# A change to a kernel

A Trainium2 kernel in raw Bass. Each change is traced through the code before it is run; then its result is given, and at the end why.

## The inputs

From the reference program:

~~~python
kernel_name = 'mk_decoder_postln_d1_seqx_r4_ea8e71'
~~~

The reference program's inputs, by name, type and shape:

~~~text
x: float32 [32, 256, 256]
ctx_1024: float32 [32, 256, 256]
mask_Bx1x1xS2_ik0: int32 [32, 1, 1, 256]
L0_attn_wq: float32 [256, 256]
L0_attn_wk: float32 [256, 256]
L0_attn_wv: float32 [256, 256]
L0_xattn_Wq: float32 [256, 256]
L0_xattn_bq: float32 [256]
L0_xattn_Wk: float32 [256, 256]
L0_xattn_bk: float32 [256]
L0_xattn_Wv: float32 [256, 256]
L0_xattn_bv: float32 [256]
L0_xattn_Wo: float32 [256, 256]
L0_xattn_bo: float32 [256]
L0_ffn_router_w: float32 [256, 8]
L0_ffn_router_b: float32 [8]
L0_ffn_w1: float32 [8, 256, 1024]
L0_ffn_b1: float32 [8, 1024]
L0_ffn_w2: float32 [8, 1024, 256]
L0_ffn_b2: float32 [8, 256]
~~~

## The kernel

This version passes the check below. Parts that the changes do not touch are left out, as marked.

~~~python
import functools
from contextlib import ExitStack
import numpy as np
import concourse.bass as bass
from concourse import mybir
F32 = mybir.dt.float32
BF16 = mybir.dt.bfloat16
U32 = mybir.dt.uint32
I32 = mybir.dt.int32
ALU = mybir.AluOpType
ACT = mybir.ActivationFunctionType
AX = mybir.AxisListType
P = 128
D = 256
H = 16
R = D // H
S = 256
T2 = S // P
# ... lines 19 to 22 left out
SCALE = 1.0 / 4.0
MASK_VALUE = -1.0e9 / SCALE
# ... lines 25 to 27 left out
DUOS = H // 2
S_BANKS, W_BANKS = 2, 4
SELF, CROSS = 0, 1
Q, K = 0, 1
E = 8
# ... lines 33 to 35 left out
TOKENS = 32 * S
CAP = -(-32 * S * 5 // (E * 4))
ROWS = E * CAP
# ... lines 39 to 42 left out
HALF = CHUNK // 2
# ... lines 44 to 52 left out
        self.sem, self.per = sem, per
    def count(self, b, k=None):
        return b * self.per + (self.per if k is None else k)
    def due(self, b, k=None):
        value = self.count(b, k)
        return not isinstance(value, int) or value > 0
# ... lines 59 to 63 left out
        self.sums = nc.dram_tensor("sums_dram", (TOKENS + SPARE * P, D), F32).ap()
# ... lines 65 to 77 left out
def attend(nc, first_weights, x_rows, x_cols, ctx_cols, mask_cols, w_self, w_cross, biases, tables, router, x2_out,
           slots, logits, NB):
    ctx = ExitStack()
    DRAMS.make(nc)
    with ctx:
        def sb(name, shape, dt=F32):
            return ctx.enter_context(nc.sbuf_tensor(name, shape, dt))
        def steps(name, per):
            return Steps(ctx.enter_context(nc.semaphore(name)), per)
        def both(name, per_self, per_cross=None):
            return [steps(name + "_self", per_self), steps(name + "_cross", per_cross or per_self)]
# ... lines 89 to 104 left out
        src = [sb("xT", [P, KD, S]), sb("ctxT", [P, KD, S])]
# ... lines 106 to 110 left out
        stack = [sb(f"stack{t}", [P, 2, GROUPS_OF_4, S]) for t in (SELF, CROSS)]
# ... lines 112 to 114 left out
        prob = sb("prob", [P, H, 2 * S])
        outT = [sb(f"outT{t}", [P, 4, S]) for t in (SELF, CROSS)]
# ... lines 117 to 119 left out
        stats = sb("stats", [P, T2, 6])
# ... lines 121 to 126 left out
        x1T = sb("x1T", [P, KD, S])
        att2 = sb("att2", [P, T2, D])
        attT = sb("attT", [P, KD, S])
# ... lines 130 to 132 left out
        x2T = sb("x2T", [P, KD, S])
        fill = sb("fill", [P, SPARE, ROW])
        send = sb("send", [P, 2, TOP, T2, ROW])
        lg = sb("lg", [P, T2, E])
        best = sb("best", [P, T2, E])
        which = sb("which", [P, T2, E], U32)
        below = sb("below", [P, T2, E])
        grown = sb("grown", [P, T2, E])
        total = sb("total", [P, T2])
        share = sb("share", [P, T2])
        gate = sb("gate", [P, TOP, T2])
        pick = sb("pick", [P, TOP, T2, E])
        chosen = sb("chosen", [P, T2, E], BF16)
        base = sb("base", [P, TOP, T2])
        carry = sb("carry", [P, E])
        pos = sb("pos", [P, T2, E])
        at_pos = sb("at_pos", [P, TOP, T2, E])
        own = sb("own", [P, TOP, T2])
        slot_f = sb("slot_f", [P, TOP, T2])
        beyond = sb("beyond", [P, TOP, T2])
        slot_u = sb("slot_u", [P, TOP, T2], U32)
        token = sb("token", [P, T2])
        expert = sb("expert", [P, E])
        count_i = sb("count_i", [P, SPARE], I32)
        token_i = sb("token_i", [P, T2], I32)
        expert_i = sb("expert_i", [P, E], I32)
        upto_f = sb("upto_f", [P, P])
        upto = sb("upto_b", [P, P], BF16)
        ones_b = sb("ones_b", [P, P], BF16)
        spin = sb("spin", [P, 512], BF16)
        ps_s = ctx.enter_context(nc.psum_tensor("ps_s", [P, S_BANKS, T2, S], F32))
        ps_e = ctx.enter_context(nc.psum_tensor("ps_e", [P, 2, T2, S], F32))
        ps_w = ctx.enter_context(nc.psum_tensor("ps_w", [P, W_BANKS, 512], F32))
        load_first = steps("load_first", 4 * 16)
        load_w = steps("load_w", 12 * 16)
        src_in = both("src_in", 16)
        res_in = steps("res_in", 16)
        max_in = both("max_in", 2 * 4 * 16)
        x2_sent = steps("x2_sent", 16)
        consts = steps("consts", 2)
        filled = steps("filled", 7)
        masks = steps("masks", 4)
        zeroed = steps("zeroed", 2)
        tables_made = steps("tables_made", 6)
        top = steps("top", 5)
        grew = steps("grew", 1)
        shared = steps("shared", 2)
        chose = steps("chose", 4)
        count_mm = steps("count_mm", 1)
        count_ev = steps("count_ev", 2)
        slotted = steps("slotted", 8)
        owned = steps("owned", 1)
        rows_sent = steps("rows_sent", TOP)
        gone = steps("gone", 16 * TOP * T2)
        slots_zero = ctx.enter_context(nc.semaphore("slots_zero"))
        spin_made = ctx.enter_context(nc.semaphore("spin_made"))
        v_mm = both("v_mm", 1)
        v_ev = both("v_ev", 1)
        qk_mm = both("qk_mm", 2)
        qk_ev = both("qk_ev", 6, 2)
        pad = both("pad", 2, 5)
        tr_mm = both("tr_mm", 4)
        tr_ev = both("tr_ev", 4)
        s_mm = both("s_mm", DUOS)
        s_max = both("s_max", H)
        neg_mm = both("neg_mm", 2)
        neg_ev = both("neg_ev", 2)
        e_mm = both("e_mm", DUOS)
        e_exp = both("e_exp", H)
        pv_mm = both("pv_mm", 2)
        pv_ev = both("pv_ev", 2)
        o_mm = both("o_mm", 2)
        ln = both("ln", 12, 11)
        ln_r = both("ln_r", 2)
        col_mm = both("col_mm", 1)
        col_ev = both("col_ev", 1)
        proj_mm = steps("proj_mm", 1)
        x1b_made = steps("x1b_made", 1)
        x2T_mm = steps("x2T_mm", 1)
        x2T_ev = steps("x2T_ev", 1)
        r_mm = steps("r_mm", 1)
        r_ev = steps("r_ev", 1)
        fences = {e: ctx.enter_context(nc.semaphore("fence_" + e)) for e in ("pool", "dve")}
        def slots_of(emit, eng):
            def step(i):
                emit(i, SELF, CROSS, i, i - 2)
                emit(i, CROSS, SELF, i - 1, i)
            for i in range(NB + 3):
                step(i)
        def there(b):
            return not isinstance(b, int) or 0 <= b < NB
        def score_tile(X, bX, Y, bY, m):
            return ps_e if m % 2 == 1 and not there(bY) else ps_s
        def shift_tile(X, bX, Y, bY, m):
            return ps_s if m % 2 == 1 and not there(bX) else ps_e
# ... lines 228 to 232 left out
        def max_columns(X, p):
            g, j = divmod(p, HG)
            return smax[X][:, :].rearrange("p (f j g t) -> p f j g t", f=2, j=HG, g=2)[:, g // 2, j:j + 2, g % 2, :]
        at = [dict(out_rows=1, project=(2, 3, 5, 5), x2_columns=3, columns=4, stack_k=6, route=6,
                   stack_q=7, values=(7, 7)),
              dict(out_rows=1, project=(2, 2, 3, 3), columns=5, count=5, stack_k=5, project_out=6,
                   stack_q=6, values=(7, 7))]
        MAX1, STACK_K1, STACK_Q1, MAX0 = 1, 1, 2, 5
        uses = []
        for X, Y, oX, oY in ((SELF, CROSS, 0, -2), (CROSS, SELF, -1, 0)):
            a = at[X]
            for m in range(DUOS):
                if m == 0:
                    uses.append(("pv", X, 1, oX - 1))
                elif m == DUOS // 2:
# ... lines 248 to 278 left out
        def bank(name, T, k=0):
# ... lines 280 to 290 left out
        block = ctx.enter_context(nc.Block())
# ... lines 292 to 302 left out
        def _(sp):
# ... lines 304 to 327 left out
            def store_x2(b):
# ... lines 329 to 331 left out
                sp.dma_start(DRAMS.sums[bass.ds(b * S, S), :].rearrange("(t p) d -> p t d", p=P),
# ... lines 333 to 361 left out
            sp.wait_ge(slots_zero, (E + 1) * 16)
        @block.tensor
        def _(pe):
            pe.wait_ge(spin_made, 1)
            def keep_warm(n):
                for _ in range(n):
                    nc.tensor.matmul(ps_s[:, 0, :, :].rearrange("p t s -> p (t s)"), spin[:, 0:P], spin[:, :],
# ... lines 369 to 375 left out
            def take_bank(name, T, b, k=0):
                n = bank(name, T, k)
                if n in held:
                    steps_of, at_b, at_k = held[n]
                    pe.wait_ge(steps_of.sem, steps_of.count(at_b, at_k))
                held[n] = reader(name, T, b, k)
            def values(X, b, t):
# ... lines 383 to 388 left out
                for k in range(KD):
                    mm = nc.tensor.matmul(work("values", X)[:, t * D:(t + 1) * D], src[X][:, k, t * P:(t + 1) * P],
                                          wv[X][:, k, :], start=(k == 0), stop=(k == KD - 1))
                if t == T2 - 1:
                    mm.then_inc(v_mm[X].sem, 1)
            def project(Y, b, n):
                half, piece = divmod(n, 2)
# ... lines 396 to 400 left out
                if Y == SELF:
                    mm = nc.tensor.matmul(out, src[SELF][:, piece, half * P:(half + 1) * P], wqk[SELF][:, piece, :],
                                          start=(piece == 0), stop=(piece == KD - 1))
                else:
                    part, left = ((K, src[CROSS]), (Q, x1T))[half]
                    if n == 2:
                        pe.wait_ge(col_ev[SELF].sem, col_ev[SELF].count(b))
                    for k in range(KD):
                        mm = nc.tensor.matmul(out[:, piece * D:(piece + 1) * D], left[:, k, piece * P:(piece + 1) * P],
                                              wqk[CROSS][:, k, part * D:(part + 1) * D],
                                              start=(k == 0), stop=(k == KD - 1))
                if piece == 1:
                    mm.then_inc(qk_mm[Y].sem, 1)
            def make_stack(name, Y, b, half):
                part = K if name == "stack_k" else Q
                if Y == CROSS and part == Q:
                    pe.wait_ge(qk_ev[CROSS].sem, qk_ev[CROSS].count(b))
                else:
                    pe.wait_ge(pad[Y].sem, pad[Y].count(b))
                take_bank(name, Y, b, half)
                for gg in range(2):
                    g = 2 * half + gg
                    for t in range(T2):
                        mm = nc.tensor.transpose(work(name, Y, half)[:, gg * S + t * P:gg * S + (t + 1) * P],
                                                 padded[Y][:, t, part, HG * g:HG * g + HG, :]
                                                 .rearrange("p h r -> p (h r)"), ident[:, :])
                mm.then_inc(tr_mm[Y].sem, 1)
            def strip(h, rows):
                return slice(STRIP * (h % HG), STRIP * (h % HG) + rows)
            tile_reader = {}
            def take_tile(tile, steps_of, b, m):
                if tile.name in tile_reader:
                    reads, at_b, at_k = tile_reader[tile.name]
                    pe.wait_ge(reads.sem, reads.count(at_b, at_k))
                tile_reader[tile.name] = (steps_of, b, 2 * m + 2)
            def duo(X, bX, Y, bY, m):
                if there(bX):
                    if m % 4 == 0:
                        pe.wait_ge(tr_ev[X].sem, tr_ev[X].count(bX, m // 2 + 2))
                    scores = score_tile(X, bX, Y, bY, m)
                    take_tile(scores, s_max[X], bX, m)
                if there(bY):
                    if m % 4 == 0:
                        pe.wait_ge(max_in[Y].sem, max_in[Y].count(bY, 64 + 16 * m))
                    shifted = shift_tile(X, bX, Y, bY, m)
                    take_tile(shifted, e_exp[Y], bY, m)
                for t in range(T2):
                    if there(bX):
                        for p in (2 * m, 2 * m + 1):
                            rows = strip(p, SCORE_ROWS)
                            mm = nc.tensor.matmul(scores[:, p % 2, t, :],
                                                  stack[X][rows, Q, p // HG, t * P:(t + 1) * P],
                                                  stack[X][rows, K, p // HG, :], start=True, stop=True)
                        if t == T2 - 1:
                            mm.then_inc(s_mm[X].sem, 1)
                    if there(bY):
                        for p in (2 * m, 2 * m + 1):
                            h = shifted_head(p)
                            rows = strip(h, SHIFT_ROWS)
                            mm = nc.tensor.matmul(shifted[:, p % 2, t, :],
                                                  stack[Y][rows, K, h // HG, t * P:(t + 1) * P],
                                                  stack[Y][rows, Q, h // HG, :], start=True, stop=True)
                        if t == T2 - 1:
                            mm.then_inc(e_mm[Y].sem, 1)
            def with_values(Y, b, half):
                pe.wait_ge(e_exp[Y].sem, e_exp[Y].count(b, H // 2 * (half + 1)))
                if half == 0:
                    pe.wait_ge(v_ev[Y].sem, v_ev[Y].count(b))
                take_bank("pv", Y, b, half)
                for gg in range(2):
                    for t in range(T2):
                        for j in range(HG):
                            h = HG * (2 * half + gg) + j
                            mm = nc.tensor.matmul(work("pv", Y, half)[32 * j:32 * j + 32, gg * S:(gg + 1) * S],
                                                  val[Y][:, t, h, :], prob[:, h, t * S:(t + 1) * S],
                                                  start=(t == 0), stop=(t == T2 - 1))
                mm.then_inc(pv_mm[Y].sem, 1)
            def out_rows(X, b, t):
                pe.wait_ge(pv_ev[X].sem, pv_ev[X].count(b))
                take_bank("out_rows", X, b, t)
                for g in range(4):
                    mm = nc.tensor.transpose(work("out_rows", X, t)[:, g * P:(g + 1) * P], outT[X][:, g, t * P:(t + 1) * P], ident[:, :])
                mm.then_inc(o_mm[X].sem, 1)
            def columns(X, b):
                pe.wait_ge(ln[X].sem, ln[X].count(b, 12 if X == SELF else 4))
                take_bank("columns", X, b)
                rows = x1 if X == SELF else att2
                for k in range(KD):
                    for t in range(T2):
                        mm = nc.tensor.transpose(work("columns", X)[:, k * S + t * P:k * S + (t + 1) * P],
                                                 rows[:, t, k * P:(k + 1) * P], ident[:, :])
                mm.then_inc(col_mm[X].sem, 1)
            def project_out(b):
                pe.wait_ge(col_ev[CROSS].sem, col_ev[CROSS].count(b))
                take_bank("project_out", CROSS, b)
                for t in range(T2):
                    for k in range(KD):
                        mm = nc.tensor.matmul(work("project_out", CROSS)[:, t * D:(t + 1) * D],
                                              attT[:, k, t * P:(t + 1) * P], wo[:, k, :],
                                              start=(k == 0), stop=(k == KD - 1))
                mm.then_inc(proj_mm.sem, 1)
            def x2_columns(b):
                pe.wait_ge(ln[CROSS].sem, ln[CROSS].count(b))
                take_bank("x2_columns", CROSS, b)
                for k in range(KD):
                    for t in range(T2):
                        mm = nc.tensor.transpose(work("x2_columns", CROSS)[:, k * S + t * P:k * S + (t + 1) * P],
                                                 x2[:, t, k * P:(k + 1) * P], ident[:, :])
                mm.then_inc(x2T_mm.sem, 1)
            def route(b):
                pe.wait_ge(x2T_ev.sem, x2T_ev.count(b))
                take_bank("route", CROSS, b)
                for t in range(T2):
                    for k in range(KD):
                        mm = nc.tensor.matmul(work("route", CROSS)[:, t * 8:(t + 1) * 8], x2T[:, k, t * P:(t + 1) * P],
                                              rw[:, k, :], start=(k == 0), stop=(k == KD - 1))
                mm.then_inc(r_mm.sem, 1)
            def count(b):
                if b == 0:
                    pe.wait_ge(tables_made.sem, tables_made.count(0))
                pe.wait_ge(chose.sem, chose.count(b, 3))
                take_bank("count", CROSS, b)
                out = work("count", CROSS)
                nc.tensor.matmul(out[:, 0:E], upto[:, :], chosen[:, 0, :], start=True, stop=True)
                nc.tensor.matmul(out[:, E:2 * E], upto[:, :], chosen[:, 1, :], start=True, stop=False)
                nc.tensor.matmul(out[:, E:2 * E], ones_b[:, :], chosen[:, 0, :], start=False, stop=True)
                nc.tensor.matmul(out[:, 2 * E:3 * E], ones_b[:, :], chosen[:, 0, :], start=True, stop=False)
                nc.tensor.matmul(out[:, 2 * E:3 * E], ones_b[:, :], chosen[:, 1, :], start=False, stop=True)\
                  .then_inc(count_mm.sem, 1)
            def max_rows(X, b, half):
                pe.wait_ge(s_max[X].sem, s_max[X].count(b, H // 2 * (half + 1)))
# ... lines 532 to 534 left out
            def emit(i, X, Y, bX, bY):
                a = at[X]
                for m in range(DUOS):
# ... lines 538 to 540 left out
                    elif m == DUOS // 2 and there(bY):
# ... lines 542 to 571 left out
                        if there(bX) and m == a["values"][t]:
                            values(X, bX, t)
                    if (i, X, m) in spins:
                        pe.wait_ge(s_max[CROSS].sem, s_max[CROSS].count(last))
                        pe.wait_ge(e_exp[CROSS].sem, e_exp[CROSS].count(last))
                        keep_warm(spins[i, X, m])
            for n in range(4):
                project(SELF, 0, n)
            pe.wait_ge(consts.sem, consts.count(0))
            make_stack("stack_k", SELF, 0, 0)
            make_stack("stack_q", SELF, 0, 0)
            slots_of(emit, pe)
        @block.scalar
        def _(act):
            def empty_rows(n):
                act.wait_ge(zeroed.sem, zeroed.count(0))
                if n < E:
                    act.dma_start(DRAMS.slots[n * SPARE * P:(n + 1) * SPARE * P, :]
                                  .rearrange("(k p) d -> p k d", p=P), fill[:, :, :]).then_inc(slots_zero, 16)
                else:
                    act.dma_start(DRAMS.sums[TOKENS:TOKENS + SPARE * P, :].rearrange("(k p) d -> p k d", p=P),
                                  fill[:, :, 0:D]).then_inc(slots_zero, 16)
            def stack_columns(name, Y, b, half):
                part = K if name == "stack_k" else Q
                act.wait_ge(tr_mm[Y].sem, tr_mm[Y].count(b, 2 * half + (1 if part == K else 2)))
                if part == K and e_mm[Y].due(b - 1, 4 * half + 4):
                    act.wait_ge(e_mm[Y].sem, e_mm[Y].count(b - 1, 4 * half + 4))
                nc.scalar.copy(stack[Y][:, part, 2 * half:2 * half + 2, :],
                               work(name, Y, half).rearrange("p (g s) -> p g s", g=2)).then_inc(tr_ev[Y].sem, 1)
            def exponentials(Y, b, m, shifted):
                act.wait_ge(e_mm[Y].sem, e_mm[Y].count(b, m + 1))
                if m % 4 == 0:
                    half = m // 4
                    if pv_mm[1 - Y].due(before(Y, b)):
                        act.wait_ge(pv_mm[1 - Y].sem, pv_mm[1 - Y].count(before(Y, b), half + 1))
                    if pv_mm[Y].due(b - 1):
                        act.wait_ge(pv_mm[Y].sem, pv_mm[Y].count(b - 1, half + 1))
                h = shifted_head(2 * m)
                nc.scalar.activation(prob[:, h:h + 2, :].rearrange("p h s -> p (h s)"),
                                     shifted[:, :, :, :].rearrange("p h t s -> p (h t s)"),
                                     ACT.Exp, scale=SCALE).then_inc(e_exp[Y].sem, 2)
            def out_columns(Y, b, half):
                act.wait_ge(pv_mm[Y].sem, pv_mm[Y].count(b, half + 1))
                if half == 0:
                    if o_mm[Y].due(b - 1):
                        act.wait_ge(o_mm[Y].sem, o_mm[Y].count(b - 1))
                nc.scalar.copy(outT[Y][:, 2 * half:2 * half + 2, :],
                               work("pv", Y, half).rearrange("p (g s) -> p g s", g=2)).then_inc(pv_ev[Y].sem, 1)
            def max_rows(X, b, half):
                act.wait_ge(neg_mm[X].sem, neg_mm[X].count(b, half + 1))
                if max_in[X].due(b - 1):
                    act.wait_ge(max_in[X].sem, max_in[X].count(b - 1))
                nc.scalar.copy(nrows[X][half][:, :], work("max_rows", X, half)[0:H, 0:P]).then_inc(neg_ev[X].sem, 1)
            def columns(X, b):
                act.wait_ge(col_mm[X].sem, col_mm[X].count(b))
                if X == SELF:
                    if qk_mm[CROSS].due(b - 1):
                        act.wait_ge(qk_mm[CROSS].sem, qk_mm[CROSS].count(b - 1))
                else:
                    if proj_mm.due(b - 1):
                        act.wait_ge(proj_mm.sem, proj_mm.count(b - 1))
                nc.scalar.copy((x1T if X == SELF else attT)[:, :, :],
                               work("columns", X).rearrange("p (k s) -> p k s", k=KD)).then_inc(col_ev[X].sem, 1)
            def x2_columns(b):
                act.wait_ge(x2T_mm.sem, x2T_mm.count(b))
                if r_mm.due(b - 1):
                    act.wait_ge(r_mm.sem, r_mm.count(b - 1))
                nc.scalar.copy(x2T[:, :, :], work("x2_columns", CROSS).rearrange("p (k s) -> p k s", k=KD)).then_inc(x2T_ev.sem, 1)
            def gates(b):
                act.wait_ge(top.sem, top.count(b))
                if chose.due(b - 1):
                    act.wait_ge(chose.sem, chose.count(b - 1))
                nc.scalar.activation(grown[:, :, :], below[:, :, :], ACT.Exp).then_inc(grew.sem, 1)
            def rows_to_send(b):
                act.wait_ge(ln[CROSS].sem, ln[CROSS].count(b))
                if gone.due(b - 2):
                    act.wait_ge(gone.sem, gone.count(b - 2))
                for c in range(TOP):
                    nc.scalar.copy(send[:, b % 2, c, :, 0:D], x2[:, :, :]).then_inc(rows_sent.sem, 1)
            def emit(i, X, Y, bX, bY):
                a = at[X]
                for m in range(DUOS):
                    n = (2 * i + X - 1) * DUOS + m
                    if 0 <= n <= E:
                        empty_rows(n)
                    if there(bY):
                        exponentials(Y, bY, m, shift_tile(X, bX, Y, bY, m))
                    if m == 0 and there(bX - 1):
                        out_columns(X, bX - 1, 1)
                    elif m == DUOS // 2 and there(bY):
                        out_columns(Y, bY, 0)
                    if there(bY) and m == MAX1:
                        max_rows(Y, bY, 1)
                    if there(bX) and m == STACK_K1:
                        stack_columns("stack_k", X, bX, 1)
                    if there(bX) and m == STACK_Q1:
                        stack_columns("stack_q", X, bX, 1)
                    if there(i - 3) and m == a.get("x2_columns"):
                        x2_columns(i - 3)
                    if there(bX - 1) and m == a["columns"]:
                        columns(X, bX - 1)
                    if there(bX) and m == MAX0:
                        max_rows(X, bX, 0)
                    if there(i - 3) and X == SELF and m == 5:
                        rows_to_send(i - 3)
                    if there(i - 3) and X == CROSS and m == 1:
                        gates(i - 3)
                    if there(bY + 1) and m == a["stack_k"]:
                        stack_columns("stack_k", Y, bY + 1, 0)
                    if there(bY + 1) and m == a["stack_q"]:
                        stack_columns("stack_q", Y, bY + 1, 0)
            stack_columns("stack_k", SELF, 0, 0)
            stack_columns("stack_q", SELF, 0, 0)
            slots_of(emit, act)
        @block.vector
        def _(dve):
            nc.vector.memset(spin[:, :], 1.0).then_inc(spin_made, 1)
            def masks_of_all():
                dve.wait_ge(load_w.sem, load_w.count(0))
                nc.vector.tensor_copy(mask_f[:, :], mask_i[:, :]).then_inc(masks.sem, 1)
                dve.wait_ge(masks.sem, masks.count(0, 1))
                nc.vector.tensor_scalar(hidden_f[:, :], mask_f[:, :], 0.0, None, ALU.is_equal).then_inc(masks.sem, 1)
                dve.wait_ge(masks.sem, masks.count(0, 2))
                by_tile = hidden_f[:, :].rearrange("p (b t) -> p b t", t=T2)
                nc.vector.tensor_scalar(mask_all[:, :, :, 0], by_tile, -1.0, 1.0, ALU.mult, ALU.add).then_inc(masks.sem, 1)
                nc.vector.tensor_scalar(mask_all[:, :, :, 1], by_tile, MASK_VALUE, None, ALU.mult).then_inc(masks.sem, 1)
            nc.vector.memset(padded[SELF][:, :, :, :, :], 0.0).then_inc(consts.sem, 1)
            dve.wait_ge(consts.sem, consts.count(0, 1))
            for t in range(T2):
                nc.vector.memset(padded[SELF][:, t, Q, :, MASK_ROW], 1.0)
                last = nc.vector.memset(padded[SELF][:, t, K, :, MAX_ROW], -1.0)
            last.then_inc(consts.sem, 1)
            dve.wait_ge(load_first.sem, load_first.count(0))
            def maxima(X, b, p, scores):
                dve.wait_ge(s_mm[X].sem, s_mm[X].count(b, p // 2 + 1))
                if p % (H // 2) == 0:
                    if neg_mm[X].due(b - 1, p // (H // 2) + 1):
                        dve.wait_ge(neg_mm[X].sem, neg_mm[X].count(b - 1, p // (H // 2) + 1))
                nc.vector.tensor_reduce(max_columns(X, p), scores[:, :, :, :], AX.X, ALU.max)\
                  .then_inc(s_max[X].sem, 2)
            def values(X, b):
                dve.wait_ge(v_mm[X].sem, v_mm[X].count(b))
                if pv_mm[X].due(b - 1):
                    dve.wait_ge(pv_mm[X].sem, pv_mm[X].count(b - 1))
                rows = work("values", X).rearrange("p (t h r) -> p t h r", t=T2, h=H)
                if X == SELF:
                    nc.vector.tensor_copy(val[X][:, :, :, 0:R], rows).then_inc(v_ev[X].sem, 1)
                else:
                    bias = bias_v[:, :].rearrange("p (h r) -> p h r", h=H).unsqueeze(1).to_broadcast([P, T2, H, R])
                    nc.vector.tensor_tensor(val[X][:, :, :, 0:R], rows, bias, ALU.add).then_inc(v_ev[X].sem, 1)
            def cross_part(b, half):
                part = (K, Q)[half]
                dve.wait_ge(qk_mm[CROSS].sem, qk_mm[CROSS].count(b, half + 1))
                rows = work("project", CROSS, half).rearrange("p (t h r) -> p t h r", t=T2, h=H)
                bias = bias_qk[:, part * D:(part + 1) * D].rearrange("p (h r) -> p h r", h=H).unsqueeze(1)\
                    .to_broadcast([P, T2, H, R])
                if part == K:
                    if pad[CROSS].due(b - 1):
                        dve.wait_ge(pad[CROSS].sem, pad[CROSS].count(b - 1))
                    out = keys[:, :, :].rearrange("p t (h r) -> p t h r", h=H)
                else:
                    if tr_mm[CROSS].due(b - 1):
                        dve.wait_ge(tr_mm[CROSS].sem, tr_mm[CROSS].count(b - 1))
                    out = padded[CROSS][:, :, Q, :, 0:R]
                nc.vector.tensor_tensor(out, rows, bias, ALU.add).then_inc(qk_ev[CROSS].sem, 1)
# ... lines 737 to 750 left out
            def mean_and_variance(X, b, done, rows, st):
                s = ln[X]
                dve.wait_ge(s.sem, s.count(b, done))
                for t in range(T2):
                    nc.vector.bn_stats(st[:, t, :], rows[:, t, :]).then_inc(s.sem, 1)
                dve.wait_ge(s.sem, s.count(b, done + 2))
                dve.sem_inc(fences["dve"])
                for t in range(T2):
                    nc.vector.bn_aggr(mv[X][:, t, :], st[:, t, :]).then_inc(s.sem, 1)
            def normalise(X, b, rows, out):
                s = ln[X]
                dve.wait_ge(ln_r[X].sem, ln_r[X].count(b))
                for t in range(T2):
                    nc.vector.tensor_scalar(out[:, t, :], rows[:, t, :], mv[X][:, t, 0:1], rstd[X][:, t:t + 1],
                                            ALU.subtract, ALU.mult).then_inc(s.sem, 1)
            def divide(X, b, t):
                s, dst = ln[X], (att, att2)[X]
                dve.wait_ge(o_mm[X].sem, o_mm[X].count(b, t + 1))
                heads = work("out_rows", X, t).rearrange("p (h r) -> p h r", h=H)
                if t == 0:
                    if col_mm[X].due(b - 1):
                        dve.wait_ge(col_mm[X].sem, col_mm[X].count(b - 1))
                    if s.due(b - 1):
                        dve.wait_ge(s.sem, s.count(b - 1))
                    if ln[1 - X].due(before(X, b)):
                        dve.wait_ge(ln[1 - X].sem, ln[1 - X].count(before(X, b), 4))
                nc.vector.reciprocal(rden[:, t, :], heads[:, :, R]).then_inc(s.sem, 1)
                dve.wait_ge(s.sem, s.count(b, 2 * t + 1))
                nc.vector.tensor_tensor(dst[:, t, :].rearrange("p (h r) -> p h r", h=H), heads[:, :, 0:R],
                                        rden[:, t, :].unsqueeze(2).to_broadcast([P, H, R]), ALU.mult)\
                  .then_inc(s.sem, 1)
            def first_norm(b):
                dve.wait_ge(res_in.sem, res_in.count(b))
                dve.wait_ge(ln[SELF].sem, ln[SELF].count(b, 4))
                for t in range(T2):
                    nc.vector.tensor_tensor(y[:, t, :], att[:, t, :], x_res[:, t, :], ALU.add).then_inc(ln[SELF].sem, 1)
                mean_and_variance(SELF, b, 6, y, stats)
            def first_normed(b):
                if col_mm[SELF].due(b - 1):
                    dve.wait_ge(col_mm[SELF].sem, col_mm[SELF].count(b - 1))
                if x1b_made.due(b - 1):
                    dve.wait_ge(x1b_made.sem, x1b_made.count(b - 1))
                normalise(SELF, b, y, x1)
            def second_norm(b):
                dve.wait_ge(proj_mm.sem, proj_mm.count(b))
                dve.wait_ge(x1b_made.sem, x1b_made.count(b))
                nc.vector.tensor_tensor(y2[:, :, :].rearrange("p t d -> p (t d)"), work("project_out", CROSS),
                                        x1b[:, :, :].rearrange("p t d -> p (t d)"), ALU.add).then_inc(ln[CROSS].sem, 1)
                mean_and_variance(CROSS, b, 5, y2, stats2)
            def second_normed(b):
                if x2_sent.due(b - 1):
                    dve.wait_ge(x2_sent.sem, x2_sent.count(b - 1))
                if x2T_mm.due(b - 1):
                    dve.wait_ge(x2T_mm.sem, x2T_mm.count(b - 1))
                if rows_sent.due(b - 1):
                    dve.wait_ge(rows_sent.sem, rows_sent.count(b - 1))
                normalise(CROSS, b, y2, x2)
            def routing_logits(b):
                dve.wait_ge(r_mm.sem, r_mm.count(b))
                if chose.due(b - 1):
                    dve.wait_ge(chose.sem, chose.count(b - 1))
                nc.vector.tensor_tensor(lg[:, :, :], work("route", CROSS)[:, 0:T2 * E].rearrange("p (t e) -> p t e", e=E),
                                        rb[:, :].unsqueeze(1).to_broadcast([P, T2, E]), ALU.add).then_inc(r_ev.sem, 1)
# ... lines 814 to 821 left out
                nc.vector.tensor_tensor(below[:, :, :], best[:, :, :], best[:, :, 0:1].to_broadcast([P, T2, E]),
                                        ALU.subtract).then_inc(top.sem, 1)
            def shares(b):
# ... lines 825 to 827 left out
                nc.vector.tensor_reduce(total[:, :], grown[:, :, :], AX.X, ALU.add).then_inc(shared.sem, 1)
                dve.wait_ge(shared.sem, shared.count(b, 1))
                nc.vector.reciprocal(share[:, :], total[:, :]).then_inc(shared.sem, 1)
            def choose(b):
# ... lines 832 to 838 left out
                nc.vector.tensor_tensor(pick[:, :, :, :].rearrange("p c t e -> p t c e"),
                                        expert[:, :].unsqueeze(1).unsqueeze(1).to_broadcast([P, T2, TOP, E]),
                                        which[:, :, 0:TOP].unsqueeze(3).to_broadcast([P, T2, TOP, E]), ALU.is_equal)\
# ... lines 842 to 850 left out
            def positions(b):
                dve.wait_ge(count_mm.sem, count_mm.count(b))
                if slotted.due(b - 1):
                    dve.wait_ge(slotted.sem, slotted.count(b - 1))
                    dve.wait_ge(count_ev.sem, count_ev.count(b - 1))
                ps = work("count", CROSS)
                nc.vector.scalar_tensor_tensor(pos[:, :, :], ps[:, 0:T2 * E].rearrange("p (t e) -> p t e", e=E), -1.0,
                                               carry[:, :].unsqueeze(1).to_broadcast([P, T2, E]), ALU.add, ALU.add)\
                  .then_inc(count_ev.sem, 1)
                dve.wait_ge(count_ev.sem, count_ev.count(b, 1))
                nc.vector.tensor_tensor(carry[:, :], carry[:, :], ps[:, T2 * E:(T2 + 1) * E], ALU.add)\
                  .then_inc(count_ev.sem, 1)
            def own_positions(b):
                dve.wait_ge(slotted.sem, slotted.count(b, 1))
                nc.vector.tensor_reduce(own[:, :, :], at_pos[:, :, :, :], AX.X, ALU.add).then_inc(owned.sem, 1)
            def emit(i, X, Y, bX, bY):
                for p in range(H):
                    if i == 0 and X == SELF and p == 5:
                        masks_of_all()
                        dve.wait_ge(filled.sem, filled.count(0))
                    if there(bX) and p % 2 == 0:
                        maxima(X, bX, p, score_tile(X, bX, Y, bY, p // 2))
                    if X == SELF:
                        if there(i - 3) and p == 1:
                            second_normed(i - 3)
                        if there(bX - 1) and p == 3:
                            divide(SELF, bX - 1, 0)
                            divide(SELF, bX - 1, 1)
                        if there(bX - 1) and p == 5:
                            first_norm(bX - 1)
                        if there(bX - 1) and p == 7:
                            first_normed(bX - 1)
                        if there(bY + 1) and p == 9:
                            cross_part(bY + 1, 0)
                        if there(bY + 1) and p == 11:
                            cross_part(bY + 1, 1)
                        if there(bX) and p == 15:
                            values(SELF, bX)
                    else:
                        if there(i - 3) and p == 1:
                            routing_logits(i - 3)
                        if there(bX - 1) and p == 3:
                            divide(CROSS, bX - 1, 0)
                            divide(CROSS, bX - 1, 1)
                        if there(bY + 1) and p == 5:
                            turn(bY + 1, 0)
                        if there(bY + 1) and p == 7:
                            turn(bY + 1, 1)
                        if there(i - 3) and p == 9:
                            shares(i - 3)
                            choose(i - 3)
                        if there(i - 3) and p == 13:
                            positions(i - 3)
                        if there(bX - 1) and p == 13:
                            second_norm(bX - 1)
# ... lines 906 to 913 left out
        def _(pool):
# ... lines 915 to 924 left out
            def masked_keys(b):
# ... lines 926 to 933 left out
                for t in range(T2):
                    nc.gpsimd.tensor_copy(padded[CROSS][:, t, K, :, MASK_ROW],
# ... lines 936 to 938 left out
                for t in range(T2):
                    nc.gpsimd.tensor_scalar(padded[CROSS][:, t, K, :, 0:R], by_head(keys, t), mask_now[:, t, 0:1],
# ... lines 941 to 955 left out
            def tables_for_routing():
# ... lines 957 to 959 left out
                nc.gpsimd.iota(expert_i[:, :], [[1, E]], base=0, channel_multiplier=0)
# ... lines 961 to 988 left out
            def place(b):
# ... lines 990 to 993 left out
                nc.gpsimd.tensor_scalar(token[:, :], token[:, :], float(S), None, ALU.add).then_inc(s.sem, 1)
# ... lines 995 to 1005 left out
            def scatter(b):
                pool.wait_ge(slotted.sem, slotted.count(b))
                pool.wait_ge(rows_sent.sem, rows_sent.count(b))
                pool.wait_ge(slots_zero, (E + 1) * 16)
# ... lines 1010 to 1035 left out
            def other_constants():
# ... lines 1037 to 1040 left out
                for t in range(T2):
                    nc.gpsimd.memset(padded[CROSS][:, t, Q, :, MASK_ROW], 1.0)
                    last = nc.gpsimd.memset(padded[CROSS][:, t, K, :, MAX_ROW], -1.0)
# ... lines 1044 to 1064 left out
        self.sems, self.per = sems, per
    def count(self, q, parity):
        return q * (self.per // 2) + (self.per - parity * (self.per // 2))
    def due(self, q):
        return not isinstance(q, int) or q >= 0
def dispatch(nc, x2_dram, slots, slot_s):
    return
class ExpertWeights:
    def __init__(self, nc, ctx, ident_dram, w1, b1, w2, b2):
        def sb(name, shape):
            return ctx.enter_context(nc.sbuf_tensor(name, shape, F32))
# ... lines 1076 to 1081 left out
        self.id_in = ctx.enter_context(nc.semaphore("m_id"))
        self.come = Turns([ctx.enter_context(nc.semaphore("w_in0")), ctx.enter_context(nc.semaphore("w_in1"))], 64)
# ... lines 1084 to 1098 left out
def combine(nc, x2_dram, results, slot_g, weight, out):
    slots, results, *of_experts = ASKED.of_experts
    with ExitStack() as ctx:
        weights = ExpertWeights(nc, ctx, *of_experts)
# ... lines 1103 to 1107 left out
        run_experts(nc, ctx, weights, out)
def run_experts(nc, ctx, weights, out):
    per_expert = CAP // CHUNK
    def sb(name, shape, dt=F32):
        return ctx.enter_context(nc.sbuf_tensor(name, shape, dt))
    def sem(name):
        return ctx.enter_context(nc.semaphore(name))
# ... lines 1115 to 1122 left out
    ps_t = ctx.enter_context(nc.psum_tensor("m_ps_t", [P, 2, 512], F32))
    ps_h = ctx.enter_context(nc.psum_tensor("m_ps_h", [P, 4, 512], F32))
    ps_o = ctx.enter_context(nc.psum_tensor("m_ps_o", [P, 2, 512], F32))
# ... lines 1126 to 1154 left out
    block = ctx.enter_context(nc.Block())
# ... lines 1156 to 1215 left out
    def _(pe):
        pe.wait_ge(id_in, 16)
        def to_columns(q, u, c):
# ... lines 1219 to 1224 left out
            for k in range(KD):
                mm = nc.tensor.transpose(ps_t[:, c % 2, k * P:(k + 1) * P], rows[:, u, c, k * P:(k + 1) * P],
                                         ident[:, :])
            mm.then_inc(t_mm.sem, 1)
        def hidden(q, u, pe_, e):
# ... lines 1230 to 1232 left out
            for m in range(FT):
                for half in range(2):
# ... lines 1235 to 1240 left out
                    for k in range(KD):
                        mm = nc.tensor.matmul(ps_h[:, n % 4, 0:HALF], w1_sb[:, pe_, k, m * P:(m + 1) * P],
                                              cols[:, u, k, half * HALF:(half + 1) * HALF],
                                              start=(k == 0), stop=(k == KD - 1))
                    mm.then_inc(h_mm.sem, 1)
                if 0 <= m - 2 < CT and q + 1 < CHUNKS:
                    to_columns(q + 1, 1 - u, m - 2)
        def output(q, pe_):
            for c in range(CT):
# ... lines 1250 to 1254 left out
                for k in range(FT):
                    if c == 0:
                        pe.wait_ge(h_ev.sem, h_ev.count(q, 2 * k + 2))
                    mm = nc.tensor.matmul(ps_o[:, c % 2, 0:D], hid[:, k, c * P:(c + 1) * P], w2_sb[:, pe_, k, :],
                                          start=(k == 0), stop=(k == FT - 1))
                mm.then_inc(o_mm.sem, 1)
# ... lines 1261 to 1267 left out
    def _(act):
# ... lines 1269 to 1280 left out
        for q in range(GROUPS):
            act.wait_ge(inv.sem, inv.count(q))
            for g in range(GT):
                nc.scalar.activation(out_tile[:, q, g, :], out_tile[:, q, g, :], ACT.Identity, bias=shift[:, q, g:g + 1],
                                     scale=rstd[:, q, g:g + 1]).then_inc(normed.sem, 1)
# ... lines 1286 to 1323 left out
def rope_tables():
    inverse = (1.0 / 10000.0 ** (np.arange(0, R, 2, dtype=np.float32) / np.float32(R))).astype(np.float32)
    angle = np.outer(np.arange(S, dtype=np.float32), inverse).astype(np.float32)
    return np.cos(angle), np.sin(angle)
def program(nc, a, out):
    NB = 32
    x2_dram = nc.dram_tensor("x2_dram", (NB, S, D), F32).ap()
# ... lines 1331 to 1333 left out
    with ExitStack() as ctx:
        slot_s = ctx.enter_context(nc.sbuf_tensor("slot_s", [P, TOP, TILES], U32))
        slot_g = ctx.enter_context(nc.sbuf_tensor("slot_g", [P, TOP, TILES], U32))
        weight = ctx.enter_context(nc.sbuf_tensor("weight", [P, TOP, TILES], F32))
        logits = ctx.enter_context(nc.sbuf_tensor("logits", [P, NB, T2, E], F32))
# ... lines 1339 to 1347 left out
def kernel(**inputs):
# ... lines 1349 to 1355 left out
    arrays = {
# ... lines 1357 to 1373 left out
        "b1": array("L0_ffn_b1").reshape(E, FT, P).transpose(0, 2, 1),
# ... lines 1375 to 1380 left out
        "rank": np.arange(E, 0, -1).astype(np.float32),
        "first_slot": (np.arange(E) * CAP).astype(np.float32),
# ... lines 1383 to 1389 left out
    out = nc.dram_tensor("out_0", (32, S, D), F32, kind="ExternalOutput").ap()
# ... lines 1391 to 1393 left out
~~~

## The check

Each version is built for the chip and then run in the instruction-level simulator with its race detector on. The run must end, and the outputs must be finite and agree with the reference within bounds. A version can fail by a data race, a semaphore race, a deadlock, NaN or inf, wrong values, a read of memory that it has not written, or a refusal by the build. The simulator fills memory that was never written with NaN and refuses most reads of bytes that still belong to an earlier tile.

## Change 1, to the kernel above

~~~diff
--- before.py
+++ after.py
@@ -160,8 +160,8 @@
         upto = sb("upto_b", [P, P], BF16)
         ones_b = sb("ones_b", [P, P], BF16)
         spin = sb("spin", [P, 512], BF16)
-        ps_s = ctx.enter_context(nc.psum_tensor("ps_s", [P, S_BANKS, T2, S], F32))
-        ps_e = ctx.enter_context(nc.psum_tensor("ps_e", [P, 2, T2, S], F32))
+        ps_s = ctx.enter_context(nc.psum_tensor("ps_s", [P, T2, 2, S], F32))
+        ps_e = ctx.enter_context(nc.psum_tensor("ps_e", [P, T2, 2, S], F32))
         ps_w = ctx.enter_context(nc.psum_tensor("ps_w", [P, W_BANKS, 512], F32))
         load_first = steps("load_first", 4 * 16)
         load_w = steps("load_w", 12 * 16)
@@ -193,11 +193,11 @@
         pad = both("pad", 2, 5)
         tr_mm = both("tr_mm", 4)
         tr_ev = both("tr_ev", 4)
-        s_mm = both("s_mm", DUOS)
+        s_mm = both("s_mm", T2 * DUOS)
         s_max = both("s_max", H)
         neg_mm = both("neg_mm", 2)
         neg_ev = both("neg_ev", 2)
-        e_mm = both("e_mm", DUOS)
+        e_mm = both("e_mm", T2 * DUOS)
         e_exp = both("e_exp", H)
         pv_mm = both("pv_mm", 2)
         pv_ev = both("pv_ev", 2)
@@ -428,40 +428,40 @@
             def strip(h, rows):
                 return slice(STRIP * (h % HG), STRIP * (h % HG) + rows)
             tile_reader = {}
-            def take_tile(tile, steps_of, b, m):
-                if tile.name in tile_reader:
-                    reads, at_b, at_k = tile_reader[tile.name]
+            def take_tile(tile, t, steps_of, b, m):
+                if (tile.name, t) in tile_reader:
+                    reads, at_b, at_k = tile_reader[tile.name, t]
                     pe.wait_ge(reads.sem, reads.count(at_b, at_k))
-                tile_reader[tile.name] = (steps_of, b, 2 * m + 2)
+                tile_reader[tile.name, t] = (steps_of, b, T2 * m + t + 1)
             def duo(X, bX, Y, bY, m):
                 if there(bX):
                     if m % 4 == 0:
                         pe.wait_ge(tr_ev[X].sem, tr_ev[X].count(bX, m // 2 + 2))
                     scores = score_tile(X, bX, Y, bY, m)
-                    take_tile(scores, s_max[X], bX, m)
                 if there(bY):
                     if m % 4 == 0:
                         pe.wait_ge(max_in[Y].sem, max_in[Y].count(bY, 64 + 16 * m))
                     shifted = shift_tile(X, bX, Y, bY, m)
-                    take_tile(shifted, e_exp[Y], bY, m)
-                for t in range(T2):
+                for t in range(T2):
+                    if there(bX):
+                        take_tile(scores, t, s_max[X], bX, m)
+                    if there(bY):
+                        take_tile(shifted, t, e_exp[Y], bY, m)
                     if there(bX):
                         for p in (2 * m, 2 * m + 1):
                             rows = strip(p, SCORE_ROWS)
-                            mm = nc.tensor.matmul(scores[:, p % 2, t, :],
+                            mm = nc.tensor.matmul(scores[:, t, p % 2, :],
                                                   stack[X][rows, Q, p // HG, t * P:(t + 1) * P],
                                                   stack[X][rows, K, p // HG, :], start=True, stop=True)
-                        if t == T2 - 1:
-                            mm.then_inc(s_mm[X].sem, 1)
+                        mm.then_inc(s_mm[X].sem, 1)
                     if there(bY):
                         for p in (2 * m, 2 * m + 1):
                             h = shifted_head(p)
                             rows = strip(h, SHIFT_ROWS)
-                            mm = nc.tensor.matmul(shifted[:, p % 2, t, :],
+                            mm = nc.tensor.matmul(shifted[:, t, p % 2, :],
                                                   stack[Y][rows, K, h // HG, t * P:(t + 1) * P],
                                                   stack[Y][rows, Q, h // HG, :], start=True, stop=True)
-                        if t == T2 - 1:
-                            mm.then_inc(e_mm[Y].sem, 1)
+                        mm.then_inc(e_mm[Y].sem, 1)
             def with_values(Y, b, half):
                 pe.wait_ge(e_exp[Y].sem, e_exp[Y].count(b, H // 2 * (half + 1)))
                 if half == 0:
@@ -594,12 +594,11 @@
             def stack_columns(name, Y, b, half):
                 part = K if name == "stack_k" else Q
                 act.wait_ge(tr_mm[Y].sem, tr_mm[Y].count(b, 2 * half + (1 if part == K else 2)))
-                if part == K and e_mm[Y].due(b - 1, 4 * half + 4):
-                    act.wait_ge(e_mm[Y].sem, e_mm[Y].count(b - 1, 4 * half + 4))
+                if part == K and e_mm[Y].due(b - 1, T2 * (4 * half + 4)):
+                    act.wait_ge(e_mm[Y].sem, e_mm[Y].count(b - 1, T2 * (4 * half + 4)))
                 nc.scalar.copy(stack[Y][:, part, 2 * half:2 * half + 2, :],
                                work(name, Y, half).rearrange("p (g s) -> p g s", g=2)).then_inc(tr_ev[Y].sem, 1)
             def exponentials(Y, b, m, shifted):
-                act.wait_ge(e_mm[Y].sem, e_mm[Y].count(b, m + 1))
                 if m % 4 == 0:
                     half = m // 4
                     if pv_mm[1 - Y].due(before(Y, b)):
@@ -607,9 +606,10 @@
                     if pv_mm[Y].due(b - 1):
                         act.wait_ge(pv_mm[Y].sem, pv_mm[Y].count(b - 1, half + 1))
                 h = shifted_head(2 * m)
-                nc.scalar.activation(prob[:, h:h + 2, :].rearrange("p h s -> p (h s)"),
-                                     shifted[:, :, :, :].rearrange("p h t s -> p (h t s)"),
-                                     ACT.Exp, scale=SCALE).then_inc(e_exp[Y].sem, 2)
+                for t in range(T2):
+                    act.wait_ge(e_mm[Y].sem, e_mm[Y].count(b, T2 * m + t + 1))
+                    nc.scalar.activation(prob[:, h:h + 2, t * S:(t + 1) * S], shifted[:, t, :, :],
+                                         ACT.Exp, scale=SCALE).then_inc(e_exp[Y].sem, 1)
             def out_columns(Y, b, half):
                 act.wait_ge(pv_mm[Y].sem, pv_mm[Y].count(b, half + 1))
                 if half == 0:
@@ -703,12 +703,13 @@
             last.then_inc(consts.sem, 1)
             dve.wait_ge(load_first.sem, load_first.count(0))
             def maxima(X, b, p, scores):
-                dve.wait_ge(s_mm[X].sem, s_mm[X].count(b, p // 2 + 1))
                 if p % (H // 2) == 0:
                     if neg_mm[X].due(b - 1, p // (H // 2) + 1):
                         dve.wait_ge(neg_mm[X].sem, neg_mm[X].count(b - 1, p // (H // 2) + 1))
-                nc.vector.tensor_reduce(max_columns(X, p), scores[:, :, :, :], AX.X, ALU.max)\
-                  .then_inc(s_max[X].sem, 2)
+                for t in range(T2):
+                    dve.wait_ge(s_mm[X].sem, s_mm[X].count(b, p + t + 1))
+                    nc.vector.tensor_reduce(max_columns(X, p)[:, :, t], scores[:, t, :, :], AX.X, ALU.max)\
+                      .then_inc(s_max[X].sem, 1)
             def values(X, b):
                 dve.wait_ge(v_mm[X].sem, v_mm[X].count(b))
                 if pv_mm[X].due(b - 1):
~~~

### Trace

**1. The diff in order.**
- `ps_s` and `ps_e` change from `[P, 2, T2, S]` to `[P, T2, 2, S]`. The size is unchanged and the axes swap.
- `s_mm` and `e_mm` go from `DUOS` (8) to `T2 * DUOS` (16) per batch.
- `take_tile` is keyed by `(tile.name, t)`, its recorded count is `T2 * m + t + 1`, and it is called inside the `t` loop.
- `duo` writes `scores[:, t, p % 2, :]` and `shifted[:, t, p % 2, :]`, and increments after each `t`.
- `stack_columns` scales its `e_mm` count by `T2`.
- `exponentials` becomes two activations, each with its own wait and an increment of 1.
- `maxima` becomes two reduces, each with its own wait and an increment of 1.

**2. Banks before and after.** One index of the first free axis covers 2 · 256 · 4 = 2048 bytes, which is one PSUM bank.
- Before, `[:, p % 2, t, :]` put the even head in bank 0 and the odd head in bank 1, with both `t` in each.
- After, `[:, t, p % 2, :]` puts both heads of `t = 0` in bank 0 (columns 0–255 and 256–511), and both heads of `t = 1` in bank 1.

Total space is unchanged. Each output is 256 fp32, within one bank. `keep_warm` uses `ps_s[:, 0, :, :]`, still 512 columns of one bank.

**3. Semaphore counts for scores.** Batch 0 of SELF:
- m = 0: PE raises `s_mm` to 1 after `t = 0` and to 2 after `t = 1`. `maxima` with p = 0 waits for `p + t + 1` = 1, then 2.
- m = 3: PE reaches 7 and 8; p = 6 waits for 7 and 8.
- m = 7: 15 and 16; p = 14 waits for 15 and 16.
- Batch 1 starts from 16 and `count(1, 1)` = 17.

`s_max` rises by 1 twice per duo, 16 per batch, equal to `H`. The PE wait in `max_rows` for `H // 2 * (half + 1)` = 8 is met by the second reduce of m = 3. These counts agree.

**4. Counts for exponentials.** `e_mm` is waited at `T2 * m + t + 1`: 1 and 2 for m = 0, 15 and 16 for m = 7. `e_exp` reaches 8 after m = 3 and 16 after m = 7, as `with_values` expects. In `stack_columns`, half 0 waits for `count(b - 1, 8)`, the end of m = 3, and half 1 for `count(b - 1, 16)`. At b = 0 these are -8 and 0, so `due` is false for both. Any use of `s_mm` or `e_mm` in left-out lines is not visible.

**5. Can PE and a reader form a cycle?** At m = 1, PE takes `(ps_s, 0)` and waits for `s_max` 1, which the first reduce of m = 0 supplies from `s_mm` 1. It then takes `(ps_e, 0)` and waits for `e_exp` 1, supplied from `e_mm` 1. Neither reader needs anything from m = 1. At m = 7 the recorded counts are 13 and 14 from m = 6. Where `score_tile` alternates tiles the dictionary entry is per tile name, so the right reader is found. No cycle closes in the printed lines.

**6. Reader operands.** `max_columns(X, p)` is `[P, 2, T2]`; `[:, :, t]` gives `[P, 2]`, and the reduce of `scores[:, t, :, :]`, shape `[P, 2, S]`, over X gives `[P, 2]`. The values land where they did. `prob[:, h:h + 2, t * S:(t + 1) * S]` is `[P, 2, S]`, matching `shifted[:, t, :, :]`, and `with_values` still reads `prob[:, h, t * S:...]`. ACT and DVE may read PSUM.

**7. A reader beside PE.** While ACT or DVE reads index `t = 0`, PE writes `t = 1`. Is that one bank? By step 2 they are different banks, and `duo` rewrites the same bank only after `take_tile`'s wait. Engine against engine is clean.

**8. PE against PE in one bank.** Within one `t`, the code issues two matmuls with no wait between them:
`for p in (2 * m, 2 * m + 1): rows = strip(p, SCORE_ROWS)`.
`strip` returns `STRIP * (h % HG)` onward. The definitions are left out, but `with_values` uses `32 * j` for j in `range(HG)`, and `make_stack` transposes HG heads into the stack's 128 partitions. That fits HG = 4 and STRIP = 32.

So at m = 0 the operands of p = 0 start at partition 0 and those of p = 1 at partition 32: row tiles 0 and 1. At m = 1 they start at 64 and 96. The row tile follows the operands' start partition.

For m = 0, t = 0:
- p = 0: row tile 0, writes bank 0 columns 0–255, all 128 partitions.
- p = 1: row tile 1, writes bank 0 columns 256–511, all 128 partitions.

Does queue order separate them? The Trainium skill's TensorE page says matmuls on different row groups run concurrently, starting about 4 ns apart. In-order start and end does not keep their writes apart in time. Its PSUM page says different row tiles may not access one bank at the same time, that software must synchronise them, and that such writes into one bank and quadrant raised a collision even though columns were involved rather than partitions. Disjoint columns therefore do not help.

Before the change, p = 0 and p = 1 went to banks 0 and 1. The second `t` returned to bank 0 with the same strip, so one bank saw only one row tile per duo, and `take_tile` stood between duos. The swap removes exactly that separation. No wait closes this.

**9. The same for shifted scores.** `h = shifted_head(p)`; `exponentials` writes heads `h:h + 2` from one pair, so the pair is two adjacent heads with strips 32 apart. Both go to `shifted[:, t, ...]`, one bank. The conflict repeats in every duo.

**10. `start=True` twice in one bank.** The second clears the bank's written bits but not its data, and neither matmul accumulates afterward, so values would survive this rule.

**11. Weighing.** Counts, shapes and reader ordering hold. The fault is step 8: two unordered matmuls from different row tiles writing one PSUM bank, from the first duo and on every schedule. The forecast is a PSUM bank conflict reported as a race. The remaining doubt is whether the detector models row tiles of a single engine.

Verdict before the run: it fails with a data race (chance of passing: 22 in 100).

### Result

The version failed with a data race.

~~~text
PsumBankConflict: PSUM bank conflict (core 0): PE WRITE(ps_s) and the earlier PE WRITE(ps_s) both use PSUM bank 0, partitions 0-31, and nothing orders them: the earlier instruction is PE instruction #25 and engine PE is only synchronized with PE instructions through #24. PSUM collision: two Tensor Engine matmuls from different row tiles (stationary operands at SBUF partitions 0 and 32, tiling mode 32x128) write the same PSUM bank quadrant (partitions 0-127 and 0-127) without ordering. The PE array runs different row tiles of one tiling mode concurrently; on trn2 this is NRT error 1004 (PSUM_COLLISION) at 4 or more fp32 columns per matmul and silently wrong sums at 1-2 columns.
Prior Instruction I-1161 :  PE Matmult wait:S[tr_ev_self]>=2 out=[dt.float32@ps_s_set:[[1024, 128], [1, 256]]] in=[dt.float32@stack0_set+1024:[[2048, 17], [1, 256]], dt.float32@stack0_set:[[2048, 17], [1, 128]]] start_tensor_calc=True stop_tensor_calc=True tile_size=(32, 128) tile_position=(0, 0) 
Current Instruction I-1162 :  PE Matmult out=[dt.float32@ps_s_set+256:[[1024, 128], [1, 256]]] in=[dt.float32@stack0_set+66560:[[2048, 17], [1, 256]], dt.float32@stack0_set+65536:[[2048, 17], [1, 128]]] start_tensor_calc=True stop_tensor_calc=True tile_size=(32, 128) tile_position=(32, 0)  update:S[s_mm_self]++1
~~~

## Trying a fix

Step 8 found this: I-1161 and I-1162 are its p = 0 and p = 1, at SBUF partitions 0 and 32, both in bank 0 of ps_s. Each bank must hold one head, as before. Handing over one head at a time keeps the split; step 9's ps_e needs it too.

~~~diff
--- before.py
+++ after.py
@@ -161,6 +161,6 @@
         ones_b = sb("ones_b", [P, P], BF16)
         spin = sb("spin", [P, 512], BF16)
-        ps_s = ctx.enter_context(nc.psum_tensor("ps_s", [P, T2, 2, S], F32))
-        ps_e = ctx.enter_context(nc.psum_tensor("ps_e", [P, T2, 2, S], F32))
+        ps_s = ctx.enter_context(nc.psum_tensor("ps_s", [P, S_BANKS, T2, S], F32))
+        ps_e = ctx.enter_context(nc.psum_tensor("ps_e", [P, 2, T2, S], F32))
         ps_w = ctx.enter_context(nc.psum_tensor("ps_w", [P, W_BANKS, 512], F32))
         load_first = steps("load_first", 4 * 16)
@@ -443,21 +443,21 @@
                         pe.wait_ge(max_in[Y].sem, max_in[Y].count(bY, 64 + 16 * m))
                     shifted = shift_tile(X, bX, Y, bY, m)
-                for t in range(T2):
+                for p in (2 * m, 2 * m + 1):
                     if there(bX):
-                        take_tile(scores, t, s_max[X], bX, m)
+                        take_tile(scores, p % 2, s_max[X], bX, m)
                     if there(bY):
-                        take_tile(shifted, t, e_exp[Y], bY, m)
+                        take_tile(shifted, p % 2, e_exp[Y], bY, m)
                     if there(bX):
-                        for p in (2 * m, 2 * m + 1):
+                        for t in range(T2):
                             rows = strip(p, SCORE_ROWS)
-                            mm = nc.tensor.matmul(scores[:, t, p % 2, :],
+                            mm = nc.tensor.matmul(scores[:, p % 2, t, :],
                                                   stack[X][rows, Q, p // HG, t * P:(t + 1) * P],
                                                   stack[X][rows, K, p // HG, :], start=True, stop=True)
                         mm.then_inc(s_mm[X].sem, 1)
                     if there(bY):
-                        for p in (2 * m, 2 * m + 1):
+                        for t in range(T2):
                             h = shifted_head(p)
                             rows = strip(h, SHIFT_ROWS)
-                            mm = nc.tensor.matmul(shifted[:, t, p % 2, :],
+                            mm = nc.tensor.matmul(shifted[:, p % 2, t, :],
                                                   stack[Y][rows, K, h // HG, t * P:(t + 1) * P],
                                                   stack[Y][rows, Q, h // HG, :], start=True, stop=True)
@@ -607,7 +607,7 @@
                         act.wait_ge(pv_mm[Y].sem, pv_mm[Y].count(b - 1, half + 1))
                 h = shifted_head(2 * m)
-                for t in range(T2):
-                    act.wait_ge(e_mm[Y].sem, e_mm[Y].count(b, T2 * m + t + 1))
-                    nc.scalar.activation(prob[:, h:h + 2, t * S:(t + 1) * S], shifted[:, t, :, :],
+                for n in range(2):
+                    act.wait_ge(e_mm[Y].sem, e_mm[Y].count(b, 2 * m + n + 1))
+                    nc.scalar.activation(prob[:, h + n, :], shifted[:, n, :, :].rearrange("p t s -> p (t s)"),
                                          ACT.Exp, scale=SCALE).then_inc(e_exp[Y].sem, 1)
             def out_columns(Y, b, half):
@@ -707,7 +707,7 @@
                     if neg_mm[X].due(b - 1, p // (H // 2) + 1):
                         dve.wait_ge(neg_mm[X].sem, neg_mm[X].count(b - 1, p // (H // 2) + 1))
-                for t in range(T2):
-                    dve.wait_ge(s_mm[X].sem, s_mm[X].count(b, p + t + 1))
-                    nc.vector.tensor_reduce(max_columns(X, p)[:, :, t], scores[:, t, :, :], AX.X, ALU.max)\
+                for n in range(2):
+                    dve.wait_ge(s_mm[X].sem, s_mm[X].count(b, p + n + 1))
+                    nc.vector.tensor_reduce(max_columns(X, p)[:, n, :], scores[:, n, :, :], AX.X, ALU.max)\
                       .then_inc(s_max[X].sem, 1)
             def values(X, b):
~~~

Within a duo each bank now receives matmuls of one head, so of one row tile, and the wait in take_tile precedes the next head's writes there. The semaphores still rise twice per duo, 16 per batch, and the PSUM total is unchanged. Both readers take one whole bank and write the same values to the same places. The main doubt is a wait on s_mm or e_mm in a left-out line that still uses the old counts. Chance of passing: 88 in 100.

The patched version passed the check.

The run confirms that the patched version passes the check in the simulator; it was not run on a chip. The patch cures the fault by giving each head of a duo its own bank. The `take_tile` call before the second head waits, if at all, for an earlier reader of that head's bank; it does not order the second head after the first. It gives up the split by `t`: each reader now takes one head. "Each bank must hold one head" is too strong, since a wait on the first matmul's completion before the second is issued would also order them. No hunk was tested alone, so the one for shifted scores is not proven by itself.

## Why change 1 failed

The rule that decides the case comes from the Trainium skill's PSUM page: two TensorE writes from different row tiles may not reach one bank and quadrant at the same time, and software has to order them. Before the change, `scores[:, p % 2, t, :]` gave each head of a duo its own bank, and `take_tile` stood between duos.

A run on the chip would be expected to fail too: the PSUM page measured error 1004 on trn2 at 4 or more columns per matmul, and each matmul here writes 256. This kernel was not run on a chip.

The trace in hindsight. Step 8 decided it, naming the bank, both row tiles and the missing wait.

One phrase in step 8 is false: a collision "even though columns were involved rather than partitions". The PSUM page's columns there are the width of each matmul; its disjoint-column measurement concerns two different engines. The rule by bank and quadrant suffices.

The recounted semaphore values in steps 3 to 5 hold. HG = 4 and STRIP = 32 rested on left-out lines; the start partitions in the message agree. Step 9 rests on the unprinted `shifted_head`, and no run reported it; the patched version puts those two heads in different banks. The doubt whether the detector models row tiles is settled: it does.

To carry over. When a change alters which PSUM bank a matmul writes, list for each bank and quadrant the start partitions of the stationary operands of the matmuls that no wait on completion orders, one after the other; two different row tiles there can collide even at disjoint columns.
